# A change to a kernel

A Trainium2 kernel in raw Bass. Each change is traced through the code before it is run; then its result is given, and at the end why.

## The inputs

From the reference program:

~~~python
kernel_name = 'mk_decoder_preln_d1_seqx_r4_457c2c'
~~~

The reference program's inputs, by name, type and shape:

~~~text
x: float32 [4, 512, 512]
itok_BxS_13_99985: int32 [4, 512]
ctx_2048: float32 [4, 512, 512]
L0_attn_w_qkv: float32 [512, 6144]
L0_attn_w_gates: float32 [512, 16]
L0_attn_w_out: float32 [2048, 512]
L0_ffn_gate_w: float32 [8, 512]
L0_ffn_expert_gate: float32 [8, 352, 512]
L0_ffn_expert_up: float32 [8, 352, 512]
L0_ffn_expert_down: float32 [8, 512, 352]
L0_ffn_shared_gate: float32 [704, 512]
L0_ffn_shared_up: float32 [704, 512]
L0_ffn_shared_down: float32 [512, 704]
~~~

## The kernel

This version passes the check below. Parts that the changes do not touch are left out, as marked.

~~~python
from contextlib import ExitStack
import concourse.bass as bass
from concourse import mybir
F32 = mybir.dt.float32
F32R = mybir.dt.float32r
ALU = mybir.AluOpType
ACT = mybir.ActivationFunctionType
P = 128
BATCH, SEQ, D = 4, 512, 512
T = BATCH * SEQ
KC = D // P
TILES = T // P
# ... lines 13 to 18 left out
BLOCK = 32
POFF = {0: 0, 1: SEQ, 3: 2 * SEQ - P, 2: 2 * SEQ}
# ... lines 21 to 30 left out
EXPERTS, TOPK, INNER = 8, 2, 352
SHARED = 2 * INNER
ETILES = TOPK * T // P + EXPERTS - 1
ETABLE = ETILES + ETILES % 2
# ... lines 35 to 38 left out
CT_COLS = TOKEN_EXPERTS * KC * D
SH_COLS, SH_REST = D, SHARED - D
SH_WIDTH = 2 * D + -(-(2 * SH_REST + EXPERTS) // 64) * 64
SH_UP_COLS, SH_DOWN_COLS = KC * SH_WIDTH, SC * D
UP, DOWN = KC * 2 * INNER, IC * D
EXP_AT = CT_COLS + SH_UP_COLS + SH_DOWN_COLS
PRE_JOBS, PRE_JOB = 34, 1536
PRE_COLS = PRE_JOBS * PRE_JOB
assert PRE_COLS >= EXP_AT + EXPERTS * (UP + DOWN)
def build(nc, x, token_ids, wqk_in, wv_in, wgates, wo_in, pre, out):
    with ExitStack() as ctx:
# ... lines 50 to 52 left out
        class Region:
            def __init__(self, start):
                self.at = start
            def __call__(self, name, shape, dt=F32):
                size = 4
                for n in shape[1:]:
                    size *= n
                if dt == F32R:
                    self.at += (OPERANDS - self.at) % OPERAND_ALIGN
                t = nc.alloc_sbuf_tensor_at(name, shape, dt, offset=self.at)
                self.at += -(-size // ALIGN) * ALIGN
                return t
        def sem(name):
            return ctx.enter_context(nc.semaphore(name))
        bank = [ctx.enter_context(nc.psum_tensor(f"bank{i}", [P, 512], F32)) for i in range(8)]
        sb = Region(SBUF0)
        resid = sb("resid", [P, TILES, D])
        ident = sb("ident", [P, P])
        earlier = sb("earlier", [P, P])
        ones = sb("ones", [P, P])
        neghalf = sb("neghalf", [P, TB])
        iota = sb("iota", [P, P])
        token = sb("token", [P, TOPK, TILES])
        spare = sb("spare", [P, 1])
        stats = sb("stats", [P, TB, 6])
        meanvar = sb("meanvar", [P, TB, 2])
        vareps = sb("vareps", [P, TB])
        rstd = sb("rstd", [P, TB])
        ids = sb("ids", [P, TILES], I32)
        slot_x = sb("slot_x", [P, TILES], U32)
        expert_x = sb("expert_x", [P, XTILES], I32)
        rows_at = sb.at
        rows = sb("rows", [P, TB, D])
        xT_odd = Region(rows_at)("xT_odd", [P, 2, KC, P], F32R)
        first_region = sb.at
        store = sb("store", [P, TOKEN_EXPERTS, 2, KC, D], F32R)
        ct_hi, ct_lo = store[:, :, 0], store[:, :, 1]
        xnT = [(store[:, at, 0], store[:, at, 1]) for at in (0, 2)]
        wv = store[:, 3]
        wv_hi, wv_lo = wv[:, 0], wv[:, 1]
        sb = Region(first_region)
        x3_late = sb("x3_late", [P, PT, D])
        routing_at = sb.at
        weights_at = first_region + 4 * TILES * D
        sb = Region(weights_at)
        expert_w = sb("expert_w", [P, 2, 2 * (UP + DOWN)], F32R)
        second_region = weights_at + 4 * 2 * (UP + DOWN)
        sb = Region(second_region)
        sh_up_hi = sb("sh_up_hi", [P, KC, SH_WIDTH], F32R)
        sh_up_lo = sb("sh_up_lo", [P, KC, SH_WIDTH], F32R)
        sh_down_hi = sb("sh_down_hi", [P, SC, D], F32R)
        sh_down_lo = sb("sh_down_lo", [P, SC, D], F32R)
        raw_at = sb.at
        x3_early = sb("x3_early", [P, PT, D])
        xT_hi = sb("xT_hi", [P, KC, P], F32R)
        xT_lo = sb("xT_lo", [P, KC, P], F32R)
        act_sb = sb("act_sb", [P, SHARED])
        aT_hi = sb("aT_hi", [P, SC, P], F32R)
        aT_lo = sb("aT_lo", [P, SC, P], F32R)
        assert sb.at <= nc.sbuf_usable_end
        early_acts = Region(raw_at)("early_acts", [P, LATE_FROM - 1 - EARLY_FROM, SHARED])
        mid_acts = Region(weights_at)("mid_acts", [P, EARLY_FROM - FULL_STEPS, SHARED])
# ... lines 115 to 120 stand in the diff
        aT_hi_odd = sb("aT_hi_odd", [P, SC, P], F32R)
        aT_lo_odd = sb("aT_lo_odd", [P, SC, P], F32R)
        assert sb.at <= routing_at
        sb = Region(second_region)
        place_hot = sb("place_hot", [P, TOPK * TILES, P], F32R)
        tile_hot = sb("tile_hot", [P, TOPK * TILES, ETABLE])
        tile_vals = sb("tile_vals", [P, TOPK * TILES, 3 * ETABLE], F32R)
        NE = EXPERTS * TILES
        class Routing:
            def __init__(self, name, at):
                self.region = sb = Region(at)
                self.chosen, self.running, self.ahead, self.places, self.above, self.restart = (
                    sb(f"{name}_{n}", [P, NE]) for n in ("chosen", "running", "ahead", "places", "above", "restart"))
                self.tile_of = sb(f"{name}_tile_of", [P, ETILES, EXPERTS - 1])
                self.tile_f = sb(f"{name}_tile_f", [P, ETILES])
                self.slot_f = sb(f"{name}_slot_f", [P, TILES])
                self.full, self.upto, self.base = (sb(f"{name}_{n}", [P, EXPERTS]) for n in ("full", "upto", "base"))
        by_router = Routing("by_router", routing_at)
        sb = by_router.region
        logits = sb("logits", [P, NE])
        choice = [sb(f"choice{c}", [P, NE]) for c in range(TOPK)]
        best = sb("best", [P, TILES, 8])
        best_at = sb("best_at", [P, TILES, 8], U32)
        best_f = sb("best_f", [P, TILES, TOPK])
        odd_f = sb("odd_f", [P, ETILES])
        share = sb("share", [P, TOPK, TILES])
        share_hi = sb("share_hi", [P, TOPK, TILES], F32R)
        share_lo = sb("share_lo", [P, TOPK, TILES])
        slot_e = sb("slot_e", [P, TOPK, TILES], U32)
        slot_bits = sb("slot_bits", [P, 2, TOPK * TILES], U32)
        slot_at = sb("slot_at", [P, 2, TOPK * TILES])
        ids_f = sb("ids_f", [P, 2, ETILES])
        weights_e = sb("weights_e", [P, ETILES])
        row_max = sb("row_max", [P, TILES])
        row_sum = sb("row_sum", [P, TILES])
        ids_e = sb("ids_e", [P, ETILES], U32)
        expert_e = sb("expert_e", [P, ETILES], I32)
        loads_e = sb("loads_e", [P, ETILES], I32)
        place_e = sb("place_e", [P, ETILES], I32)
        expert_end = sb("expert_end", [P, EXPERTS], I32)
        assert sb.at <= weights_at
        def x3(t):
            return x3_early[:, t, :] if t < PT else x3_late[:, t - PT, :]
        sb = Region(second_region)
        xn = rows
        causal = sb("causal", [P, 2, P])
        gate_den = sb("gate_den", [P, TILES, HEADS])
        denom = sb("denom", [P, TB])
        factor = sb("factor", [P, 2, TB])
        wqk = sb("wqk", [P, 2, 2, KC, DH], F32R)
        wqk_hi, wqk_lo = wqk[:, :, 0], wqk[:, :, 1]
        wo = sb("wo", [P, 2, 2, D], F32R)
        wo_hi, wo_lo = wo[:, :, 0], wo[:, :, 1]
        o_hi = sb("o_hi", [P, 2, SEQ], F32R)
        o_lo = sb("o_lo", [P, 2, SEQ], F32R)
        q = sb("q", [P, 2, SEQ], F32R)
        q_hi, q_lo = q[:, 0, :], q[:, 1, :]
        k_hi, k_lo = (sb(n, [P, SEQ], F32R) for n in ("k_hi", "k_lo"))
        by_id = Routing("by_id", sb.at)
        ids_ge = by_id.region("ids_ge", [P, TOKEN_EXPERTS + 1, TILES])
        class_len, class_end, class_base = (by_id.region(f"class_{n}", [P, CLASSES]) for n in ("len", "end", "base"))
        whole, past_first, past_second, step_first, step_second = (
            by_id.region(n, [P, TOKEN_EXPERTS]) for n in ("whole", "past_first", "past_second", "step_first", "step_second"))
        class_of = by_id.region("class_of", [P, XTILES, CLASSES - 1])
        xrows = sb("xrows", [P, TB, D])
        assert by_id.region.at <= sb.at
# ... lines 187 to 189 left out
        assert sb.at <= raw_at
        v_odd = sb("v_odd", [P, 2, TB, D], F32R)
# ... lines 192 to 195 left out
        pre_at = sb.at
        wv_raw = sb("wv_raw", [P, KC, D])
        wqk_raw = sb("wqk_raw", [P, 2, KC, DH])
        wo_raw = sb("wo_raw", [P, D])
        sb_pre = Region(pre_at)
        pre_raw = sb_pre("pre_raw", [P, PRE_JOB])
        pre_split = sb_pre("pre_split", [P, 2, PRE_JOB], F32R)
        assert sb_pre.at <= nc.sbuf_usable_end
        zeros = sb("zeros", [P, D])
        assert sb.at <= nc.sbuf_usable_end
        wqk_parts = nc.dram_tensor("wqk_parts", (HEADS, 2, P, 2 * KC * DH), F32, kind="Internal").ap()
        wo_parts = nc.dram_tensor("wo_parts", (HEADS, P, 2 * D), F32, kind="Internal").ap()
        wv_parts = nc.dram_tensor("wv_parts", (GROUPS, P, 2 * KC * D), F32, kind="Internal").ap()
        pre_parts = nc.dram_tensor("pre_parts", (P, 2, PRE_COLS), F32, kind="Internal").ap()
        xn_rows = nc.dram_tensor("xn_rows", (T, D), F32, kind="Internal").ap()
        xs = nc.dram_tensor("xs", (XTILES * P, D), F32, kind="Internal").ap()
        xs_out = nc.dram_tensor("xs_out", (XTILES * P, D), F32, kind="Internal").ap()
        x3_rows = nc.dram_tensor("x3_rows", (T + P, D), F32, kind="Internal").ap()
# ... lines 214 to 225 left out
        up_loaded down_loaded
        """ + " ".join(f"{ph}_{n}" for ph in "xse" for n in ("xT_ready", "xT_hi", "xT_lo", "up", "silu", "act", "aT_ready", "aT_hi", "aT_lo", "y", "y_out"))
        names += " " + " ".join(f"{n}{j}" for n in ("x_row", "e_row", "x_y_stored") for j in range(2))
        S = {n: sem(n) for n in names.split()}
        scat = [S[f"scat{i}"] for i in range(TB)]
        gath = [S[f"gath{i}"] for i in range(PT)]
        XT, AT, YB, X_LAST = 4, 5, 7, 6
        XT_DVE = 6
        NSUMS = SEQ // BLOCK * (P // BLOCK) * TB
        sums = bank[6][:, 0:NSUMS].rearrange("p (c a j) -> p c a j", a=P // BLOCK, j=TB)
        totals = bank[6][0:BLOCK, NSUMS:NSUMS + SEQ // BLOCK]
        FIRST_ROUTED = 12
        ZTILES = 4
        NCH = {"x": KC, "s": SC, "e": IC}
        SH_BANKS = ((0, SH_COLS), (SH_COLS, SH_COLS), (2 * SH_COLS, 2 * SH_REST + EXPERTS))
        ACT_PARTS = ((0, SH_COLS), (SH_COLS, SHARED))
        HALVES = {"x": 1, "s": 2, "e": 1}
        WIDTH = {"x": D, "s": INNER, "e": INNER}
        NSTEPS = {"x": XTILES, "s": TILES, "e": ETILES}
        def chunk(ph, c):
            total = HALVES[ph] * WIDTH[ph]
            return c * P, min(P, total - c * P)
        def by_twos(engine, step, start, stop):
            if start % 2:
                step(start // 2, 1)
                start += 1
            with engine.Fori(start // 2, stop // 2) as i:
                step(i, 0)
                step(i, 1)
            if stop % 2:
                step(stop // 2, 0)
        def by_fours(engine, step, start, stop):
            first, end = -(-start // 4), stop // 4
            for g in range(start, 4 * first):
                step(g // 4, g % 4)
            with engine.Fori(first, end) as i:
                for j in range(4):
                    step(i, j)
            for g in range(4 * end, stop):
                step(g // 4, g % 4)
        TURNED_FROM = 4
        TAIL_BANKS = ((0, 1, 2, 3), (1, 2, 3, 1))
        X_FIRST, LAST_AT = 7, 3
        HALVES_BANK = 1
        def third_bank(u):
            return 7 if u + 2 <= U - TB else 0
        FIRST_BANKS = (2, 3, 4, 6)
        FIRST_GROUPS = ((0, 2), (2, 3), (3, 4))
        FIRST_V = (0, 1, 5, 7)
        WARM = 24
        LN_LAST = 2 * BATCH + len(FIRST_GROUPS) - 1
        WG_LO = 32
        LN_X, LN_IN = 2, 5
        XN_TURN = LN_IN + 5
        def v_tile(u):
            return u + TB - 1 if 1 <= u <= U - TB else None
# ... lines 282 to 288 stand in the diff
            of = XT_DVE if ph == "e" and by_dve(g) else XT
            return bank[of][:, :].rearrange("p (k n) -> p k n", k=KC)
        LAST_PARTS = ((0, SEQ), (SEQ, SEQ), (2 * SEQ, 2 * P))
        PRE_SLOTS = [u for u in range(HEADS + 2, U) if u % TB != 1][:PRE_JOBS]
        CT_JOBS = -(-CT_COLS // PRE_JOB)
        def pre_job(u):
            return PRE_SLOTS.index(u) if u in PRE_SLOTS else None
        def xnT_slot(u):
            b, h = divmod(u, HEADS)
            t = h - XN_TURN
            return TB * (b + 1) + t if b + 1 < BATCH and 0 <= t < TB else None
        def gates_slot(u):
            b, h = divmod(u, HEADS)
            return b + 1 if b + 1 < BATCH and h == XN_TURN + TB else None
        block = ctx.enter_context(nc.Block())
        xv = x.rearrange("(t p) d -> p t d", p=P)
        ov = out[0:T].rearrange("(t p) d -> p t d", p=P)
        def triple(out_ap, a_hi, a_lo, b_hi, b_lo, first, last):
            nc.tensor.matmul(out_ap, a_hi, b_hi, start=first, stop=False)
            nc.tensor.matmul(out_ap, a_hi, b_lo, start=False, stop=False)
            return nc.tensor.matmul(out_ap, a_lo, b_hi, start=False, stop=last)
        QUADS = P // BLOCK
        def every(row, k):
            return row.rearrange("p (m k) -> p k m", k=KC)[:, k, :]
        def load_turned(tile, source, done):
            for r in range(QUADS):
                nc.sync.dma_start(tile[r * BLOCK:(r + 1) * BLOCK, :].rearrange("x (a q) -> x a q", a=QUADS),
                                  source[:, r * P:(r + 1) * P].rearrange("(a x) q -> x a q", x=BLOCK)).then_inc(done, 16)
        def plain(split):
            return split.bitcast(F32)
        def act_of(t):
            if t < FULL_STEPS or t == TILES - 1:
                return act_sb[:, :]
            if t < EARLY_FROM:
                return mid_acts[:, t - FULL_STEPS, :]
            if t < LATE_FROM - 1:
                return early_acts[:, t - EARLY_FROM, :]
            if t == LATE_FROM - 1:
                return rows[:, 2:4, :].rearrange("p a d -> p (a d)")[:, 0:SHARED]
            return late_acts[:, t - LATE_FROM, :]
        PLACES = [*range(LATE_FROM), TILES - 1, *range(LATE_FROM, TILES - 1)]
        LATE_AT = TILES - LATE
        LATE_BANKS = (3, 0, 1)
        def odd(n):
            return FULL_STEPS <= n < LATE_AT and (n - FULL_STEPS) % 2
        def aT_of(n):
            if n == LATE_AT + 1:
                return aT_hi_late, aT_lo_late
            return (aT_hi_odd, aT_lo_odd) if odd(n) or n >= LATE_AT else (aT_hi, aT_lo)
        def aT_s(n, c0, c1):
            pair = (2, 6) if n >= LATE_AT else (0, 1) if odd(n) else (AT, AT + 1)
            return bank[pair[c0 // KC]][:, c0 % KC * P:(c0 % KC + c1 - c0) * P].rearrange("p (c n) -> p c n", n=P)
        def xT_of(t):
            return (xT_odd[:, 0], xT_odd[:, 1]) if t % 2 else (xT_hi[:, :, :], xT_lo[:, :, :])
        LN_GROUPS = ((0,), (1, 2, 3)) + tuple(tuple(range(TB * b, TB * b + TB)) for b in range(1, BATCH))
        HALF = P // 2
# ... lines 345 to 356 left out
        def _(sp):
# ... lines 358 to 370 left out
            def load_ct(e):
                sp.dma_start(plain(store[:, e, :, :, :].rearrange("p l k n -> p l (k n)")), pre_parts[:, :, e * KC * D:(e + 1) * KC * D]).then_inc(S["ct_loaded"], 16)
# ... lines 373 to 396 left out
            def fill(rows_of, done, at, tiles):
                sp.dma_start(rows_of.rearrange("(t p) d -> p t d", p=P)[:, at:at + tiles, :],
                             zeros[:, :].unsqueeze(1).to_broadcast([P, tiles, D])).then_inc(S[done], 16)
# ... lines 400 to 405 left out
            fills = [(xs, "zero_filled_x", at) for at in range(0, XTILES, ZTILES)]
            sp.wait_ge(S["zeros_ready"], 1)
            for u in range(U):
# ... lines 409 to 456 left out
                if 2 <= u < 2 + len(fills):
                    rows_of, done, at = fills[u - 2]
                    fill(rows_of, done, at, min(ZTILES, rows_of.shape[0] // P - at))
                if u == 2 + len(fills):
                    for rows_of in (x3_rows, out):
# ... lines 462 to 473 left out
            def load_row(ph, source, g, j):
                load_turned(rows[:, j, :], source[bass.ds(g * P, P)], S[f"{ph}_row{j}"])
            def load_plain(ph, source, g, j):
                sp.dma_start(rows[:, j, :], source[g * P:(g + 1) * P]).then_inc(S[f"{ph}_row{j}"], 16)
            def store_y(ph, target, g, j):
                sp.wait_ge(S[f"{ph}_y_out"], g + 1)
                sp.dma_start(target[bass.ds(g * P, P)], rows[:, 2 + j, :]).then_inc(S[f"{ph}_y_stored{j}"], 16)
# ... lines 481 to 505 left out
            def store_x3(t):
                sp.wait_ge(S["x3_ready"], t + 1)
                sp.dma_start(x3_rows[t * P:(t + 1) * P], x3(t)).then_inc(S[f"x3_stored{t % 2}"], 16)
            def turn_x3(t):
                sp.wait_ge(S[f"x3_stored{t % 2}"], 16 * (t // 2) + 16)
                load_turned(x3(t), x3_rows[t * P:(t + 1) * P], S[f"x3_turned{t % 2}"])
            def load_expert(e):
                at = EXP_AT + e * (UP + DOWN)
                if e == 2:
                    sp.wait_ge(S["route_e_done"], 1)
                if e >= 2:
                    tiles_before = sp.value_load(expert_end[0:1, e - 2:e - 1], min_val=1, max_val=ETILES)
                for part, used, lo, n in (("up", "e_up", 0, UP), ("down", "e_aT_ready", UP, DOWN)):
                    if e:
                        sp.wait_ge(S[f"{part}_loaded"], 16 * e)
                    if e >= 2:
                        sp.wait_ge(S[used], tiles_before + (used == "e_aT_ready"))
                    sp.dma_start(plain(expert_w[:, e % 2, 2 * lo:2 * lo + 2 * n].rearrange("p (l n) -> p l n", l=2)),
                                 pre_parts[:, :, at + lo:at + lo + n]).then_inc(S[f"{part}_loaded"], 16)
# ... lines 525 to 553 left out
            sp.wait_ge(S["e_added"], 16 * ETILES)
# ... lines 555 to 561 left out
        def _(pool):
# ... lines 563 to 597 left out
            nc.gpsimd.iota(token[:, :, :], [[0, TOPK], [P, TILES]], base=1, channel_multiplier=1, allow_small_or_imprecise_dtypes=True).then_inc(S["zeros_ready"], 1)
# ... lines 599 to 610 left out
            def scatter_x(b, i):
                pool.wait_ge(S["xr_ready"], TB * b + i + 1)
                nc.gpsimd.indirect_dma_start(xs, bass.IndirectOffsetOnAxis(slot_x[:, TB * b + i:TB * b + i + 1], 0), xrows[:, i, :], None).then_inc(scat[i], 16)
# ... lines 614 to 628 left out
                if pre_job(u) is not None:
                    low_pre(pre_job(u))
                if b and LN_X + 3 <= h < LN_X + 5:
                    if b == 1 and h == LN_X + 3:
                        pool.wait_ge(S["zero_filled_x"], 16 * -(-XTILES // ZTILES))
                        pool.wait_ge(S["route_x_done"], 1)
                    for i in range(2 * (h - LN_X - 3), 2 * (h - LN_X - 3) + 2):
                        scatter_x(b - 1, i)
                if b and h == LN_X + 1 or b + 1 < BATCH and h == LN_IN + 1:
                    rsqrt(ln)
                    ln += 1
            last = U - 1
            pool.wait_ge(S["exp_done"], last + 1)
            nc.gpsimd.tensor_tensor(probs[:, 0:P], probs[:, 0:P], causal[:, 0, :], ALU.mult).then_inc(S["masked"], 1)
            rsqrt(ln)
            for i in range(TB):
                scatter_x(BATCH - 1, i)
            pool.wait_ge(S["y_added"], U * TB)
            for i in range(TB):
                pool.wait_ge(scat[i], 16 * BATCH)
            pieces = [(to[:, k:k + n, :], part, first + k * to.shape[2]) for to, part, first, n in (
                (sh_up_hi, 0, CT_COLS, 1), (sh_up_lo, 1, CT_COLS, 1),
                (sh_down_hi, 0, CT_COLS + SH_UP_COLS, SC // 2), (sh_down_lo, 1, CT_COLS + SH_UP_COLS, SC // 2)) for k in range(0, to.shape[1], n)]
            pool.wait_ge(S["pre_stored"], 16 * PRE_JOBS)
            for n, (to, part, first) in enumerate(pieces):
                pool.wait_ge(S["x_xT_ready"], n + 7)
                flat = plain(to.rearrange("p k n -> p (k n)"))
                half = flat.shape[1] // 2
                for at in (0, half):
                    nc.gpsimd.dma_start(flat[:, at:at + half], pre_parts[:, part, first + at:first + at + half]).then_inc(S["sh_loaded"], 16)
            def gather_x(t):
                if t >= 2:
                    pool.wait_ge(gath[(t - 2) % PT], 16 * ((t - 2) // PT) + 16)
                tiles = XEARLY if t < PT else XTILES
                nc.gpsimd.indirect_dma_start(x3(t), None, xs_out[0:tiles * P, :], bass.IndirectOffsetOnAxis(slot_x[:, t:t + 1], 0)).then_inc(gath[t % PT], 16)
            pool.wait_ge(S["sh_loaded"], 16 * SH_PIECES)
            nc.gpsimd.memset(plain(sh_down_lo[0:HALF, SC - 1, :]), 0.0).then_inc(S["sh_zeroed"], 1)
            for j in range(2):
                pool.wait_ge(S[f"x_y_stored{j}"], 16 * len(range(j, XEARLY, 2)))
            for t in range(TB):
                gather_x(t)
            rsqrt(LN_LAST)
            for t in range(TB, PT - 1):
                gather_x(t)
            rsqrt(LN_LAST + 1)
            gather_x(PT - 1)
            for j in range(2):
                pool.wait_ge(S[f"x_y_stored{j}"], 16 * len(range(j, XTILES, 2)))
            gather_x(PT)
            rsqrt(LN_LAST + 2)
            for t in range(PT + 1, TILES):
                gather_x(t)
            for k in range(3, len(LN_GROUPS)):
                rsqrt(LN_LAST + k)
            def gather(g):
                if g < 2:
# ... lines 685 to 693 stand in the diff
                    pool.wait_ge(S["e_added"], 16 * g)
                nc.gpsimd.indirect_dma_start(out, bass.IndirectOffsetOnAxis(ids_e[:, g:g + 1], 0), x3_early[:, g % E_ROWS, :], None, compute_op=ALU.add).then_inc(S["e_added"], 16)
            pool.wait_ge(S["spare_filled"], 32)
# ... lines 697 to 708 stand in the diff
            def high_v(g, k):
                if g == 0:
                    act.wait_ge(S[f"wv_first{k}"], 16)
                else:
                    act.wait_ge(S["wv_loaded"], 16 * g)
                    act.wait_ge(S["vt_ready"], TB * g)
                    act.wait_ge(S["wv_stored"], 16 * g)
                nc.scalar.activation(wv_hi[:, k, :], wv_raw[:, k, :], ACT.Copy).then_inc(S["wv_hi_done"], 1)
            def high_qk(v, c):
                act.wait_ge(S["wqk_loaded"], 16 * v + 16)
                if v:
                    act.wait_ge(S["k_ready" if c else "q_ready"], v)
                    act.wait_ge(S["wqk_stored"], 16 * v)
                nc.scalar.activation(wqk_hi[:, c, :, :], wqk_raw[:, c, :, :], ACT.Copy).then_inc(S["wqk_hi_done"], 1)
            def high_wo(w):
                act.wait_ge(S["wo_loaded"], 16 * w + 16)
                if w >= 2:
                    act.wait_ge(S["y_ready"], TB * (w - 1))
                    act.wait_ge(S["wo_stored"], 16 * w)
                nc.scalar.activation(wo_hi[:, w % 2, :], wo_raw[:, :], ACT.Copy).then_inc(S["wo_hi_done"], 1)
            def high_pre(j):
                act.wait_ge(S["pre_loaded"], 16 * j + 16)
                if j:
                    act.wait_ge(S["pre_stored"], 16 * j)
                nc.scalar.activation(pre_split[:, 0, :], pre_raw[:, :], ACT.Copy).then_inc(S["pre_hi"], 1)
            def xnT_high(t, of):
                b, i = divmod(t, TB)
                act.wait_ge(S["xnT_ready"], t + 1)
                if b >= 2:
                    act.wait_ge(S["k_ready"], HEADS * (b - 1))
                nc.scalar.activation(xnT[b % 2][0][:, :, i * P:i * P + P], bank[of][:, :].rearrange("p (k n) -> p k n", k=KC), ACT.Copy).then_inc(S["xnT_hi_done"], 1)
            def v_high(n, of):
                g, t = divmod(n, TB)
                act.wait_ge(S["vt_ready"], n + 1)
                if g >= 2:
                    act.wait_ge(S["pv_ready"], TB * (g - 1))
                nc.scalar.activation(v_of[g % 2][0][:, t, :], bank[of][:, :], ACT.Copy).then_inc(S["v_hi_done"], 1)
            def gate_copy(b):
                act.wait_ge(S["gateT_ready"], b + 1)
                if b:
                    act.wait_ge(S["gate_ready"], b)
                nc.scalar.activation(gateT[:, :], bank[3][:, :], ACT.Copy).then_inc(S["gateT_copied"], 1)
            def gate_exp(b):
                act.wait_ge(S["gate_sum"], 2 * b + 2)
                of = gate_den[:, TB * b:TB * b + TB, :]
                nc.scalar.activation(of, of, ACT.Exp, scale=-1.0).then_inc(S["gate_exp"], 1)
            def softmax_part(u):
                if u:
                    act.wait_ge(S["p_lo_done"], u)
                    act.wait_ge(S["keys_summed"], u)
                act.wait_ge(S["s_ready"], u + 1)
                for i in (0, 2, 1):
                    lo, n = LAST_PARTS[i]
                    if i == 1:
                        act.wait_ge(S["last_scores_added"], u + 1)
                    nc.scalar.activation(probs[:, lo:lo + n], bank[2 + i][:, 0:n], ACT.Tanh, scale=SCALE / SOFTCAP).then_inc(S["tanh_done"], 1)
# ... lines 765 to 834 left out
            def y_copy(ph, i, j, wait=True, of=YB):
# ... lines 836 to 838 left out
                nc.scalar.activation(rows[:, 2 + j, :], bank[of][:, :], ACT.Copy).then_inc(S[f"{ph}_y_out"], 1)
            def y_copy_e(g):
                act.wait_ge(S["e_y"], g + 1)
                if g >= E_ROWS:
                    act.wait_ge(S["e_added"], 16 * (g - E_ROWS + 1))
                nc.scalar.activation(x3_early[:, g % E_ROWS, :], bank[YB][:, :], ACT.Copy).then_inc(S["e_y_out"], 1)
# ... lines 845 to 855 left out
            def step(ph, i, j, first=False, last=False, wait=True):
                g = 2 * i + j
                W = WIDTH[ph]
# ... lines 859 to 870 left out
            def step_e(g):
# ... lines 872 to 875 left out
                if g < ETILES - 1:
# ... lines 877 to 929 left out
            def exp_logits(n, t0, t1):
                act.wait_ge(S["minus_max"], n)
                part = logits[:, t0 * EXPERTS:t1 * EXPERTS]
                nc.scalar.activation(part, part, ACT.Exp).then_inc(S["exp_router"], 1)
# ... lines 934 to 948 left out
            for g in range(ETILES):
                step_e(g)
            aT_high_s(LATE_AT + 1)
            y_copy_e(ETILES - 1)
            aT_high_s(LATE_AT + 2)
        @block.vector
        def _(dve):
# ... lines 956 to 972 left out
            def turn(tile, to=bank[XT]):
                return nc.vector.transpose(to[:, :], tile.rearrange("p (a y k) -> p k a y", a=QUADS, y=BLOCK))
# ... lines 975 to 1124 left out
            def sum_keys(u):
                for j in range(TB):
                    cols = probs[:, POFF[j]:POFF[j] + SEQ - P * j].rearrange("p (c k) -> p c k", k=BLOCK)
                    last = nc.vector.tensor_reduce(sums[:, j * P // BLOCK:, 0, j], cols, mybir.AxisListType.X, ALU.add, apply_transpose=True)
                last.then_inc(S["keys_summed"], 1)
            def add_last_scores(u):
                dve.wait_ge(S["s_ready"], u + 1)
                at = POFF[TB - 1] % SEQ
                halves = bank[HALVES_BANK][:, 0:2 * P].rearrange("p (a n) -> p n a", a=2)
                nc.vector.tensor_reduce(bank[2 + POFF[TB - 1] // SEQ][:, at:at + P], halves, mybir.AxisListType.X, ALU.add).then_inc(S["last_scores_added"], 1)
            def y_factors(u, between=None):
                b, h = divmod(u, HEADS)
                dve.wait_ge(S["keys_summed"], u + 1)
                for a in range(1, P // BLOCK):
                    last = nc.vector.tensor_copy(sums[0:BLOCK, :, a, :], sums[a * BLOCK:a * BLOCK + BLOCK, :, 0, :])
# ... lines 1140 to 1142 left out
                link(nc.vector.tensor_reduce(totals, sums[0:BLOCK, :, :, :].rearrange("p c a j -> p c (a j)"), mybir.AxisListType.X, ALU.add))
                for a in range(P // BLOCK):
                    rows_of = slice(a * BLOCK, a * BLOCK + BLOCK)
                    last = nc.vector.tensor_tensor(denom[rows_of, :], totals.rearrange("p (t a) -> p t a", a=P // BLOCK)[:, :, a], gate_den[rows_of, TB * b:TB * b + TB, h], ALU.mult)
# ... lines 1147 to 1232 left out
                    o_low(u - 1)
                if u >= 2 and v_tile(u) is not None:
                    y_add(u - 2, 3)
                if 0 < u < U - 1:
                    y_factors(u - 1, lambda: add_last_scores(u))
                elif u == 0:
                    add_last_scores(0)
                if u >= 2 and v_tile(u) is None:
                    y_add(u - 2, 3)
                route_x(u)
                if b and LN_X + 2 <= h < LN_X + 4:
                    for i in range(2 * (h - LN_X - 2), 2 * (h - LN_X - 2) + 2):
                        if b > 1:
                            dve.wait_ge(scat[i], 16 * (b - 1))
                        ln_apply(ln - 1, TB * (b - 1) + i, xrows[:, i, :], "xr_ready")
                if b + 1 < BATCH and LN_IN + 2 <= h < LN_IN + 4:
                    for i in range(2 * (h - LN_IN - 2), 2 * (h - LN_IN - 2) + 2):
                        dve.wait_ge(S["xnT_ready"], TB * b + i + 1)
                        ln_apply(ln - 1, TB * (b + 1) + i, xn[:, i, :], "xn_ready")
                if gates_slot(u):
                    gate_plus(gates_slot(u))
            p_last()
            def ln_stats_x(first, end):
                dve.wait_ge(S["y_added"], TB * U)
                for i in range(first, end):
                    ln_stats(ln, TB * (BATCH - 1) + i)
            def ln_apply_x():
                for i in range(TB):
                    dve.wait_ge(scat[i], 16 * (BATCH - 1))
                    ln_apply(ln, TB * (BATCH - 1) + i, xrows[:, i, :], "xr_ready")
            def weights_ready(part, g):
                loads = dve.value_load(loads_e[0:1, g:g + 1], min_val=16, max_val=16 * EXPERTS)
                dve.wait_ge(S[part], loads)
            def xT_low(ph, g):
                if ph == "e":
                    weights_ready("up_loaded", g)
                dve.wait_ge(S[f"{ph}_xT_hi"], g + 1)
                nc.vector.tensor_tensor(xT_lo[:, :, :], xT_bank(ph, g), xT_hi[:, :, :].bitcast(F32), ALU.subtract).then_inc(S[f"{ph}_xT_lo"], 1)
            def turn_rows_x(i, j):
                dve.wait_ge(S["x_xT_lo"], 2 * i + j)
                dve.wait_ge(S[f"x_row{j}"], 16 * QUADS * i + (16 if j else 32 - 16 * QUADS))
                turn(rows[:, j, :]).then_inc(S["x_xT_ready"], 1)
            def turn_x3(t):
                dve.wait_ge(S["s_xT_lo"], t)
                dve.wait_ge(S[f"x3_turned{t % 2}"], 16 * QUADS * (t // 2 - TURNED_FROM // 2) + 16 * QUADS)
                turn(x3(t)).then_inc(S["s_xT_ready"], 1)
            def shared_add(n):
                if n >= LATE_AT:
                    dve.wait_ge(S[f"late_loaded{n - LATE_AT}"], 16)
                dve.wait_ge(S["s_y"], n + 1)
                row = resid[:, PLACES[n], :]
                nc.vector.tensor_tensor(row, bank[y_bank(n)][:, :], row, ALU.add).then_inc(S["s_y_out"], 1)
            def turn_row_parts_e(t, lo, hi):
                if lo == 0:
                    dve.wait_ge(S[f"e_row{t % 2}"], 16 * (t // 2) + 16)
                    dve.wait_ge(S["e_xT_lo"], t - 1)
# ... lines 1289 to 1295 stand in the diff
            def step(ph, g, j=0, first=False, last=False, between=None):
                W, H = WIDTH[ph], HALVES[ph]
                for i in range(H):
                    dve.wait_ge(S[f"{ph}_silu"], H * g + i + 1)
                    part = act_sb[:, i * W:i * W + W]
                    if ph == "e":
                        nc.vector.scalar_tensor_tensor(out=part, in0=bank[1][:, 0:W], scalar=weights_e[:, g:g + 1], in1=part, op0=ALU.mult, op1=ALU.mult).then_inc(S["e_act"], 1)
                    else:
                        nc.vector.tensor_tensor(part, part, bank[X_FIRST if first else 0][:, 0:W], ALU.mult).then_inc(S["x_act"], 1)
                if not last:
                    xT_low(ph, g + 1)
                if ph == "e" and first:
                    shared_add(LATE_AT - 1)
                if between:
                    between()
                if ph == "e":
                    weights_ready("down_loaded", g)
                last_x = last and ph == "x"
                parts = LAST_PARTS_X if last_x else aT_parts(ph)
                for n, (c0, c1) in enumerate(parts):
                    w = chunk(ph, c0)[1]
                    of = last_bank(c0, c1) if last_x else aT_bank(ph, c0, c1, w)
                    read = n + 1 if last_x else sum(p[0] // KC <= c0 // KC for p in parts)
                    dve.wait_ge(S[f"{ph}_aT_hi"], len(aT_parts(ph)) * g + read)
                    nc.vector.tensor_tensor(aT_lo[0:w, c0:c1, :], of, aT_hi[0:w, c0:c1, :].bitcast(F32), ALU.subtract).then_inc(S[f"{ph}_aT_lo"], 1)
            def add_x(t):
                dve.wait_ge(gath[t % PT], 16 * (t // PT) + 16)
                row = resid[:, t, :]
                nc.vector.tensor_tensor(row, row, x3(t), ALU.add).then_inc(S["x_added"], 1)
            def stats_3(t):
                dve.wait_ge(S["x_added"], t + 1)
                ln_stats(0, t)
                for k, group in enumerate(LN_GROUPS):
                    if t == group[-1]:
                        ln_eps(LN_LAST + k, [i % TB for i in group])
            def apply_3(k):
                for t in LN_GROUPS[k]:
                    ln_apply(LN_LAST + k, t, x3(t), "x3_ready")
            def xT_low_s(t):
                dve.wait_ge(S["s_xT_hi"], t + 1)
                hi, lo = xT_of(t)
                nc.vector.tensor_tensor(lo, bank[XT][:, :].rearrange("p (k n) -> p k n", k=KC), hi.bitcast(F32), ALU.subtract).then_inc(S["s_xT_lo"], 1)
            xT_low("x", 0)
            y_factors(U - 2)
            o_low(U - 1)
            for i in range(TB):
                y_add(U - 2, i, TAIL_BANKS[0][i])
            def last_y():
                for i in range(1, TB):
                    y_add(U - 1, i, TAIL_BANKS[1][i])
            step("x", 0, first=True, between=lambda: sum_keys(U - 1))
            y_factors(U - 1)
            y_add(U - 1, 0, TAIL_BANKS[1][0])
            step("x", 1, between=last_y)
            turn_rows_x(1, 1)
            ln_stats_x(0, TB // 2)
# ... lines 1352 to 1370 left out
            def mult_s(g, i):
# ... lines 1372 to 1375 left out
                part = act_of(g)[:, lo:hi]
                nc.vector.tensor_tensor(part, part, bank[2][:, SH_REST:2 * SH_REST] if i else bank[1][:, 0:SH_COLS], ALU.mult).then_inc(S["s_act"], 1)
# ... lines 1378 to 1397 left out
            def below_max(t0, t1):
                dve.wait_ge(S["logits_read"], t1)
                part = by_tile(logits, t0, t1)
                link(nc.vector.tensor_reduce(row_max[:, t0:t1], part, mybir.AxisListType.X, ALU.max))
                nc.vector.tensor_tensor(part, part, over(row_max[:, t0:t1], t1 - t0), ALU.subtract).then_inc(S["minus_max"], 1)
            def find_best(n, t0, t1):
                dve.wait_ge(S["exp_router"], n)
                part = by_tile(logits, t0, t1)
                link(nc.vector.tensor_reduce(row_sum[:, t0:t1], part, mybir.AxisListType.X, ALU.add))
                link(nc.vector.reciprocal(row_sum[:, t0:t1], row_sum[:, t0:t1]))
                link(nc.vector.tensor_tensor(part, part, over(row_sum[:, t0:t1], t1 - t0), ALU.mult))
                for t in range(t0, t1):
                    top = nc.vector.max(best[:, t, :], part[:, t - t0, :])
                link(top)
                for t in range(t0, t1):
                    top = nc.vector.max_index(best_at[:, t, :], best[:, t, :], part[:, t - t0, :])
                link(top)
            def choose(t0, t1):
                of = slice(t0, t1)
                link(nc.vector.tensor_copy(best_f[:, of, :], best_at[:, of, 0:TOPK]))
# ... lines 1418 to 1420 left out
                for c in range(TOPK):
# ... lines 1422 to 1434 left out
            def hot_tiles():
                n = TOPK * TILES
                link(nc.vector.tensor_tensor(tile_hot[:, :, :], iota[:, 0:ETABLE].unsqueeze(1).to_broadcast([P, n, ETABLE]),
                                             slot_at[:, 1, :].unsqueeze(2).to_broadcast([P, n, ETABLE]), ALU.is_equal))
            def hot_values(i, values):
                n = TOPK * TILES
                return nc.vector.tensor_tensor(tile_vals[:, :, i * ETABLE:(i + 1) * ETABLE], tile_hot[:, :, :],
                                               values[:, :, :].rearrange("p c t -> p (c t)").unsqueeze(2).to_broadcast([P, n, ETABLE]), ALU.mult)
            def read_table():
                dve.wait_ge(S["table_ready"], 1)
                table = bank[2]
                link(nc.vector.tensor_scalar(ids_f[:, 0, :], table[:, 0:ETILES], 0.5, spare[:, 0:1], ALU.is_lt, ALU.mult))
                link(nc.vector.scalar_tensor_tensor(out=ids_f[:, 1, :], in0=table[:, 0:ETILES], scalar=-1.0, in1=ids_f[:, 0, :], op0=ALU.add, op1=ALU.add))
                nc.vector.tensor_copy(ids_e[:, :], ids_f[:, 1, :]).then_inc(S["ids_ready"], 1)
                link(nc.vector.tensor_copy(weights_e[:, :], table[:, ETABLE:ETABLE + ETILES]))
                link(nc.vector.tensor_tensor(weights_e[:, :], table[:, 2 * ETABLE:2 * ETABLE + ETILES], weights_e[:, :], ALU.add))
            def tables():
                w = by_router
                route_tiles(w, ETILES, expert_e)
# ... lines 1454 to 1498 left out
            for c in range(TOPK):
# ... lines 1500 to 1523 left out
            for g in range(ETILES - 1):
                ahead = g + 2 < ETILES and by_dve(g + 2)
# ... lines 1526 to 1528 left out
                if g + 3 < ETILES and by_dve(g + 3):
                    turn_row_parts_e(g + 3, 0, 8)
            step("e", ETILES - 1, last=True, between=lambda: aT_low_s(LATE_AT))
# ... lines 1532 to 1536 left out
        def _(pe):
# ... lines 1538 to 1604 left out
            def weights_ready(part, v, c=0):
                if part == "wqk":
# ... lines 1607 to 1610 left out
                elif part == "wv":
# ... lines 1612 to 1718 left out
            def transpose_rows_x(g):
                pe.wait_ge(S[f"x_row{g % 2}"], 16 * (g // 2) + 16)
                for k in range(KC):
                    last = nc.tensor.transpose(bank[XT][:, k * P:k * P + P], every(rows[:, g % 2, :], k), ident[:, :])
# ... lines 1723 to 1746 left out
            def act_of_chunk(ph, c):
                c0, w = chunk(ph, c)
                return every(act_sb[:, 0:D], c) if ph == "x" else act_sb[:, c0:c0 + w]
# ... lines 1750 to 1766 left out
            def matrix(g):
                e = pe.value_load(expert_x[0:1, bass.ds(g, 1)], min_val=0, max_val=TOKEN_EXPERTS - 1)
                return [lambda k, w=P, m=m: m[0:w, bass.ds(e, 1), k, :].rearrange("p a n -> p (a n)") for m in (ct_hi, ct_lo)]
# ... lines 1770 to 1798 left out
            def up_s(g, between=None):
                pe.wait_ge(S["s_xT_lo"], g + 1)
                hi, lo = xT_of(g)
                for j in range(3):
                    if g and j != 1:
                        pe.wait_ge(S["s_act"], 2 * g - 1 + j // 2)
                    at, n = SH_BANKS[j]
                    of = slice(at, at + n)
# ... lines 1807 to 1838 left out
            def slot_table():
                pe.wait_ge(S["chosen_ready"], 3)
                n = TOPK * TILES
# ... lines 1842 to 1844 left out
            def place(g):
                return pe.value_load(place_e[0:1, bass.ds(g, 1)], min_val=0, max_val=1)
            def e_up(g, p, first=False, between=None):
                products = [[lambda k, at=part + c * INNER: expert_w[:, bass.ds(p, 1), at + 2 * INNER * k:at + 2 * INNER * k + INNER].rearrange("p a n -> p (a n)")
                             for part in (0, UP)] for c in range(2)]
                up("e", g, products, first, between)
            def e_down(g, p, second, between=None):
                down("e", g, *[lambda c, w, at=part: expert_w[0:w, bass.ds(p, 1), at + c * D:at + c * D + D].rearrange("p a n -> p (a n)")
                               for part in (2 * UP, 2 * UP + DOWN)], second, between)
            def transpose_rows_e(i, j):
                pe.wait_ge(S[f"e_row{j % 2}"], 32 * i + 16 * (j // 2) + 16)
                for k in range(KC):
                    last = nc.tensor.transpose(bank[XT][:, k * P:k * P + P], rows[:, j % 4, k * P:k * P + P], ident[:, :])
                last.then_inc(S["e_xT_ready"], 1)
            def e_step(i, j, first=False, second=True, early=False):
# ... lines 1860 to 1863 left out
                else:
                    p = place(g - 1)
                    if early or not by_dve(E_ROWS + j + 1):
# ... lines 1867 to 1898 left out
            by_fours(pe, e_step, 2, ETILES - 2)
            last = ETILES - 1
# ... lines 1901 to 1904 left out
            at = place(last - 1)
            e_up(last, place(last))
            transpose_act_s(LATE_AT)
            e_down(last - 1, at, True)
            at = place(last)
            transpose_act("e", last)
            def turn_next_and_down():
                transpose_act_s(LATE_AT + 1)
                e_down(last, at, True)
# ... lines 1914 to 1916 left out
def kernel(x, itok_BxS_13_99985, ctx_2048, L0_attn_w_qkv, L0_attn_w_gates, L0_attn_w_out, L0_ffn_gate_w, L0_ffn_expert_gate, L0_ffn_expert_up, L0_ffn_expert_down, L0_ffn_shared_gate, L0_ffn_shared_up, L0_ffn_shared_down):
# ... lines 1918 to 1922 left out
    wg = np.zeros((D, P), np.float32)
# ... lines 1924 to 1926 left out
    down = np.zeros((EXPERTS, IC * P, D), np.float32)
    down[:, :INNER] = f(L0_ffn_expert_down).transpose(0, 2, 1)
    halves = [m[of] for of in (slice(0, SH_COLS), slice(SH_COLS, SHARED)) for m in (f(L0_ffn_shared_gate), f(L0_ffn_shared_up))] + [f(L0_ffn_gate_w)]
    sh_up = np.zeros((D, SH_WIDTH), np.float32)
    sh_up[:, :2 * SHARED + EXPERTS] = np.concatenate(halves, 0).T
    sh_down = np.zeros((SC * P, D), np.float32)
# ... lines 1933 to 1935 left out
    arrays = {
        "x": c(f(x).reshape(T, D)),
# ... lines 1938 to 1941 left out
        "wo_in": c(f(L0_attn_w_out).reshape(HEADS, DH, D)),
# ... lines 1943 to 1947 left out
    args.append(nc.dram_tensor("out", (T + P, D), F32, kind="ExternalOutput").ap())
    build(nc, *args)
    r = run_bass_kernel_spmd(nc, [arrays], core_ids=[0])
    return r.results[0]["out"][:T].reshape(BATCH, SEQ, D)
~~~

## The check

Each version is built for the chip and then run in the instruction-level simulator with its race detector on. The run must end, and the outputs must be finite and agree with the reference within bounds. A version can fail by a data race, a semaphore race, a deadlock, NaN or inf, wrong values, a read of memory that it has not written, or a refusal by the build. The simulator fills memory that was never written with NaN and refuses most reads of bytes that still belong to an earlier tile.

## Change 1, to the kernel above

~~~diff
--- before.py
+++ after.py
@@ -115,6 +115,8 @@
         sb = Region(second_region + 4 * 2 * (UP + DOWN))
         aT_hi_late = sb("aT_hi_late", [P, SC, P], F32R)
         aT_lo_late = sb("aT_lo_late", [P, SC, P], F32R)
+        DEEP = (0, 2)
+        more_rows = sb("more_rows", [P, len(DEEP), D])
         assert sb.at <= second_region + 4 * 2 * KC * SH_WIDTH
         sb = Region(first_region)
         late_acts = sb("late_acts", [P, LATE, SHARED])
@@ -282,7 +284,14 @@
         def v_before(u):
             return min(TB + max(u - 1, 0), U)
         SH_PIECES = 2 * (2 * KC + 4)
-        E_ROWS, E_AHEAD = 4, 6
+        E_ROWS = 4
+        def row_depth(g):
+            return 2 * E_ROWS if g % E_ROWS in DEEP else E_ROWS
+        def gathered_after(g):
+            return g - (8 if g % E_ROWS in DEEP else 6)
+        def rows_e(g):
+            at = g % E_ROWS
+            return rows[:, at, :] if g % row_depth(g) < E_ROWS else more_rows[:, DEEP.index(at), :]
         def by_dve(g):
             return g >= E_ROWS and g % 2 == 0
         def xT_bank(ph, g):
@@ -685,9 +694,9 @@
                     pool.wait_ge(S["s_xT_ready"], TILES - 1 + g)
                 else:
                     pool.wait_ge(S[f"e_row{g % 2}"], 16 * (g // 2))
-                if g >= E_ROWS:
-                    pool.wait_ge(S["e_xT_ready"], g - E_ROWS + 1)
-                nc.gpsimd.indirect_dma_start(rows[:, g % E_ROWS, :], None, x3_rows, bass.IndirectOffsetOnAxis(ids_e[:, g:g + 1], 0)).then_inc(S[f"e_row{g % 2}"], 16)
+                if g >= row_depth(g):
+                    pool.wait_ge(S["e_xT_ready"], g - row_depth(g) + 1)
+                nc.gpsimd.indirect_dma_start(rows_e(g), None, x3_rows, bass.IndirectOffsetOnAxis(ids_e[:, g:g + 1], 0)).then_inc(S[f"e_row{g % 2}"], 16)
             def add_rows(g):
                 pool.wait_ge(S["e_y_out"], g + 1)
                 if g:
@@ -697,12 +706,14 @@
             for j in range(2):
                 pool.wait_ge(S[f"x3_stored{j}"], 16 * (TILES // 2))
             pool.wait_ge(S["ids_ready"], 1)
-            for g in range(E_AHEAD):
-                gather(g)
+            for g in range(ETILES):
+                if gathered_after(g) < 0:
+                    gather(g)
             pool.wait_ge(S["stored"], 16 * (LATE_AT + 1))
             for g in range(ETILES):
-                if g + E_AHEAD < ETILES:
-                    gather(g + E_AHEAD)
+                for t in range(g, ETILES):
+                    if gathered_after(t) == g:
+                        gather(t)
                 add_rows(g)
         @block.scalar
         def _(act):
@@ -1289,7 +1300,7 @@
                 to = xT_bank("e", t)
                 for n in range(lo, hi):
                     i, q = n // QUADS, n % QUADS
-                    part = rows[i * BLOCK:(i + 1) * BLOCK, t % E_ROWS, :].rearrange("p (k n) -> p k n", k=KC)[:, :, q * BLOCK:(q + 1) * BLOCK]
+                    part = rows_e(t)[i * BLOCK:(i + 1) * BLOCK, :].rearrange("p (k n) -> p k n", k=KC)[:, :, q * BLOCK:(q + 1) * BLOCK]
                     last = nc.vector.transpose(to[q * BLOCK:(q + 1) * BLOCK, :, i * BLOCK:(i + 1) * BLOCK], part)
                 if hi == QUADS * QUADS:
                     last.then_inc(S["e_xT_ready"], 1)
~~~

### Trace

1. The diff, hunk by hunk.
   - Allocation: `DEEP = (0, 2)` and `more_rows` [P, 2, 512] fp32 are added behind `aT_lo_late`, inside the old `sh_up` area.
   - Helpers: `E_AHEAD` goes. `row_depth`, `gathered_after` and `rows_e` come in.
   - `gather`: the slot becomes `rows_e(g)`, and the free-slot wait on `e_xT_ready` uses `row_depth(g)`.
   - Pool loops: the prologue gathers every g with `gathered_after(g) < 0`. The main loop gathers each t with `gathered_after(t) == g` before `add_rows(g)`.
   - `turn_row_parts_e`: the DVE reads `rows_e(t)` instead of `rows[:, t % E_ROWS, :]`.

2. Space. UP = 4·2·352 = 2816. IC is 3 chunks, so DOWN = 1536. One expert half takes 4·2·4352 = 34816 bytes. SC is 6, so each late aT tensor is 6·128·4 = 3072 bytes, and the two end at 40960. `more_rows` adds 4096 and ends at 45056. SH_WIDTH = 1024 + 448 = 1472, so the assert's limit is 4·2·4·1472 = 47104. That leaves 2048 bytes for any operand alignment of the two F32R tensors, and the printed assert still has room.

3. Which bytes does `more_rows` cover? Offsets 40960 to 45056 from `second_region`. `sh_up_hi` takes 0 to 23552 and `sh_up_lo` takes 23552 to 47104, so `more_rows` lies on chunks k = 2 and 3 of `sh_up_lo`. `expert_w[:, 1]` ends at 34816 and the late aT pair ends at 40960. `place_hot` (16384), `tile_hot` (32·40·4 = 5120) and `tile_vals` (15360) end at 36864. `sh_down_hi` starts at 47104. `mid_acts` starts at `weights_at` and would need over 26 tiles of 2816 bytes to reach this place. The only recent user at issue is `sh_up_lo`.

4. Can `gather(4)` write `more_rows` while the last shared up-projection still reads `sh_up_lo`? Its old wait on `e_xT_ready` is gone, because row_depth(4) = 8. `gather(0)` waits only for `s_xT_ready` at TILES-1 and `gather(1)` for TILES, which says that the turned rows exist, not that `up_s` has consumed them. So the slot wait does not protect these bytes.
   The line in front of the prologue is `pool.wait_ge(S["ids_ready"], 1)`. `ids_ready` comes from `read_table`, after `dve.wait_ge(S["table_ready"], 1)`. The table is built by the PE's `slot_table`, which first waits for `chosen_ready` at 3. The choice is made from the logits of all sixteen tiles, and those logits are the EXPERTS columns in the third bank of `SH_BANKS`, the last j of `up_s`. The Trainium skill, in its TensorE page, says matmuls start and complete in program order, so the last `up_s` has finished before the table does. The write is ordered after the reads.

5. Slots, by hand. `rows_e(0)` is rows 0. `rows_e(2)` has 2 % 8 = 2, rows 2. `rows_e(4)` has 4 % 8 = 4, so `more_rows` 0. `rows_e(6)` is `more_rows` 1. `rows_e(8)` is rows 0 again, 10 is rows 2, and 12 is `more_rows` 0. Odd g have depth 4 and g % 4 is always below 4, so they stay in rows 1 and 3. The last tile, 38, has 38 % 8 = 6, so `more_rows` 1.

6. Does the PE's unchanged `transpose_rows_e`, reading `rows[:, j % 4, ...]`, ever meet a tile kept in `more_rows`? `by_dve(g)` is true for even g from 4. The PE's tiles are 0 to 3 and the odd ones, and all of these live in `rows`. In `e_step` the guard `early or not by_dve(E_ROWS + j + 1)` skips even targets. `by_fours(pe, e_step, 2, ETILES - 2)` begins with j = 2 (tile 3, odd) and then j = 3 (skipped). The call that passes `early` is not printed, but the even tiles the PE must handle are only 0 and 2. Every tile in `more_rows` is even and at least 4, and the DVE reads it through `rows_e`.

7. Gather order. gathered_after is g-6 for odd g and g-8 for even g. The prologue gives 0, 1, 2, 3, 4, 5, 6 (values -8, -5, -6, -3, -4, -1, -2). Main loop: g = 0 gives 8, g = 1 gives 7, g = 2 gives 10, g = 3 gives 9. At g = 30 it gives 38 and at g = 31 it gives 37. Every tile below 39 appears once, since t = g+8 or g+6 is never below g. Does 8 ahead of 7 disturb a count? The arrival semaphores are split by parity, `e_row{g % 2}`, and each parity ascends.

8. Arrival counts. `gather(4)` waits for `e_row0` at 32, `gather(6)` at 48, `gather(8)` at 64 and `gather(38)` at 304. So each starts only when its predecessor of the same parity has landed, and one DMA at a time feeds the semaphore. The DVE waits 16·(t//2)+16: tile 4 at 48, tile 6 at 64, tile 38 at 320. The Trainium skill's DMA page warns about two DMAs in flight on one semaphore; these waits exclude that.

9. Reuse waits. `gather(8)` waits for `e_xT_ready` at 1 and overwrites tile 0. `gather(10)` waits at 3 and overwrites tile 2. `gather(12)` waits at 5 and overwrites tile 4. `gather(38)` waits at 31, for tile 30. Odd ones are unchanged: 5 waits at 2 and 7 at 4.
   Two engines raise `e_xT_ready`, so could a count be reached without the tile in question? For 8 and 10, the DVE's first tile, 4, waits for `e_xT_lo` at 3, so counts 1 and 3 come from tiles 0 to 2. For later even tiles the threshold that guards tile 4 was already 5, used by the old `gather(8)` after `add_rows(1)`. It is now used by `gather(12)` after `add_rows(3)`, with more behind it. Tile 6's turn also needs `e_xT_lo` at 5, which covers tile 4. Odd `gather(7)` still comes after `add_rows(0)`. No reuse wait became earlier in effect.

10. Deadlock. The prologue's hardest wait is still `gather(5)` at `e_xT_ready` 2, needing tiles 0 and 1 only. `gather(6)` waits only for arrivals. In the loop, `gather(8)` at g = 0 needs tile 0 turned, and at g = t-8 an even t needs tile t-8 turned, which needs no `add_rows` of that step. Odd t at g = t-6 has the same distance as before. An even tile now comes earlier than before, so consumers lose nothing.

11. Operands. `rows_e(g)` is a [128, 512] fp32 view, sliced to 32 partitions and viewed as (k n) like the old one. The DVE has a single SBUF input and writes PSUM in fp32. `more_rows` is fp32 SBUF, legal for the indirect DMA from the Pool queue. Its first reader, tile 4, waits for its gather. `ids_e` for tiles 6 and 8 is covered by `ids_ready`, and `x3_rows` by `x3_stored` and `spare_filled`. Whether an unprinted line still uses `E_AHEAD` is not shown; the printed uses are all replaced.

12. Weighing. Space, slot mapping, arrival counts and reuse counts all close. The riskiest new access is the gather of tile 4 into bytes of `sh_up_lo` without any slot wait. It is closed by the `ids_ready` wait, through the table and the logits. The forecast is that the version runs to the end with right values.

Verdict before the run: it passes the check (chance of passing: 86 in 100).

### Result

The version passed the check.

## Why change 1 passed

A near version failed with a data race:

~~~text
RaceCondition: Single-core race (core 0)
WRITE(more_rows_89) without proper synchronization with prior op WRITE(expert_w_68) that updates up_loaded to 32, but this WRITE only waited on up_loaded >= 0. Both are SDMA packets (numbered per (queue, engine) ring, over the whole run, in the order their producers registered them): prior is packets on HWDGE queue of SP (qSPDynamicHW) engines 0,1,2,3,4,5,6,7,8,9,10,11,12,13,14,15 (#543 on engine 0); current is packets on SWDGE queue 0 (qPoolDynamic) engines 0,1,2,3,4,5,6,7,8,9,10,11,12,13,14,15 (#60 on engine 0): different DMA queues, and nothing but a waited semaphore orders packets across q [cut]
[cut]
~~~

From that version to this one:

~~~diff
--- before.py
+++ after.py
@@ -116,4 +116,6 @@
         aT_hi_late = sb("aT_hi_late", [P, SC, P], F32R)
         aT_lo_late = sb("aT_lo_late", [P, SC, P], F32R)
+        DEEP = (0, 2)
+        more_rows = sb("more_rows", [P, len(DEEP), D])
         assert sb.at <= second_region + 4 * 2 * KC * SH_WIDTH
         sb = Region(first_region)
@@ -126,7 +128,4 @@
         tile_hot = sb("tile_hot", [P, TOPK * TILES, ETABLE])
         tile_vals = sb("tile_vals", [P, TOPK * TILES, 3 * ETABLE], F32R)
-        DEEP = (0, 2)
-        more_rows = Region(second_region)("more_rows", [P, len(DEEP), D])
-        assert len(DEEP) * D <= TOPK * TILES * P
         NE = EXPERTS * TILES
         class Routing:
~~~

The change could most easily have broken in the choice of free bytes for `more_rows`. `second_region = weights_at + 4 * 2 * (UP + DOWN)` is where the second half of `expert_w` begins, and that half is 4·2·4352 = 34816 bytes. In this version `more_rows` follows `aT_lo_late` in the Region opened at `second_region + 4 * 2 * (UP + DOWN)`, so it takes 40960 to 45056 from `second_region`, past `expert_w`, past the late aT pair, and under the asserted 47104.

The near version used `Region(second_region)("more_rows", ...)`, bytes 0 to 4096, on top of `place_hot`. Its assert only compared sizes with `place_hot`. The same bytes belong to `expert_w[:, 1]`: the up part of expert 1 fills 0 to 22528. The message names that pair: `more_rows` against the `expert_w` write that brings `up_loaded` to 32, which is `load_expert(1)`. That load is on SP's queue and `gather` on the Pool queue, and no printed line of `gather` waits on `up_loaded`.

The deciding rule, from the message and the Trainium skill's DMA page, is that only a waited completion semaphore orders a DMA on the Pool queue behind an earlier one on SP's queue. At the new place the earlier readers, the shared up-projections of `sh_up_lo`, lie behind `pool.wait_ge(S["ids_ready"], 1)`.

On a chip. No chip run of this version is shown, and a pass in the simulator leaves that open.

The trace in hindsight. Steps 2 and 3 decided it: the limit of 34816 for `expert_w[:, 1]` and the start of 40960 for `more_rows` are exactly what separates this version from the racing one, although step 3 gave `expert_w` only one clause and spent its care on `sh_up_lo`. Recounted and right: 47104, 45056, chunks 2 and 3 of `sh_up_lo`, the prologue tiles 0 to 6, and the waits 32, 48, 64, 304, 1, 3, 5 and 31. Step 4 rested partly on left-out lines, the body of `up_s` and the path from logits to `chosen_ready`. The run showed no race there, and it settles the doubts of step 11 about an unseen `E_AHEAD` and of step 2 about alignment.

To carry over. When a new buffer is laid by offset over an old one, list every tensor whose byte range overlaps its own, halves of double-buffered tensors included, and check that the new writer is ordered behind every read and write of their old contents in those bytes, by DMA or engine, itself or through other engines' waits, and that every later load into those bytes is ordered behind the new buffer's last use.
